# Embedding, magnitude and causal attention, then a top-2 mixture of experts

A Trainium2 kernel in raw Bass, and a series of changes to it. Each change is traced through the code, then its result is given.

The kernel works on 32 sequences of 128 tokens in 8 groups of 4, through passes of `PASS_SLOTS = 24` slots. In each pass the tensor, scalar and vector engines follow the same slot table: the front group's projections and scores, the back group's transposed probabilities and value products, and the preparation of a later group. Matmul fills go through a ring of 3 PSUM places, handed over by `ring_full` and taken back by `ring_free`, while named semaphores order the score banks, `probs` and the weights. The magnitude weights are split into high and low parts, and the causal weights replace them in the same tiles during `mag_last`. From the `tail` pass on the vector engine ranks the experts, one-hot matmuls build the slot map, the pool engine moves rows, and the expert layers and the combination write `out`.

## The inputs

The reference program's inputs, by name, type and shape:

~~~text
x: int32 [32, 128]
itok_BS_0_4999: int32 [32, 128]
mask_BS_i0_1: int32 [32, 128]
pos_BS: int32 [32, 128]
L0_tok_word_table: float32 [30522, 192]
L0_tok_domain_table: float32 [1250, 128]
L0_tok_pos_table: float32 [128, 192]
L0_tok_type_table: float32 [2, 192]
L0_tok_proj_w: float32 [192, 128]
L0_tok_proj_b: float32 [192]
L0_tok_ln_gamma: float32 [192]
L0_tok_ln_beta: float32 [192]
L0_attn_Wqr: float32 [192, 192]
L0_attn_Wqi: float32 [192, 192]
L0_attn_Wkr: float32 [192, 192]
L0_attn_Wki: float32 [192, 192]
L0_attn_Wv: float32 [192, 192]
L0_ffn_ln1_w: float32 [192]
L0_ffn_ln1_b: float32 [192]
L0_ffn_ln2_w: float32 [192]
L0_ffn_ln2_b: float32 [192]
L0_ffn_attn_qkv_w: float32 [192, 576]
L0_ffn_attn_qkv_b: float32 [576]
L0_ffn_attn_proj_w: float32 [192, 192]
L0_ffn_attn_proj_b: float32 [192]
L0_ffn_w_g: float32 [192, 8]
L0_ffn_exp_fc_w: float32 [8, 192, 768]
L0_ffn_exp_fc_b: float32 [8, 1, 768]
L0_ffn_exp_proj_w: float32 [8, 768, 192]
L0_ffn_exp_proj_b: float32 [8, 1, 192]
~~~

## The kernel

This version passes the check below. Parts that the changes do not touch are left out, as marked.

~~~python
from contextlib import ExitStack
import concourse.bass as bass
from concourse import mybir
F32 = mybir.dt.float32
F32R = mybir.dt.float32r
BF16 = mybir.dt.bfloat16
I32 = mybir.dt.int32
U32 = mybir.dt.uint32
ALU = mybir.AluOpType
ACT = mybir.ActivationFunctionType
AX = mybir.AxisListType
SEQS, SEQ, HID = 32, 128, 192
REST = HID - 128
TOKENS = SEQS * SEQ
HEADS, HEAD_DIM = 12, 16
GROUP = 4
GROUPS = SEQS // GROUP
BLOCKS = 3
JOBS = GROUP * BLOCKS
EXPERTS, TOPK, FF = 8, 2, 768
FF_CHUNKS = FF // 128
CAP = (TOPK * 5 * TOKENS) // (4 * EXPERTS)
CAP += CAP % 2
SLOTS = EXPERTS * CAP
CAP_TILES = CAP // 128
CHUNKS = [(0, 4), (4, 4), (8, 2)]
MASKED = -1.0e30
WORD_EPS, LN_EPS = 1e-12, 1e-5
PASS_SLOTS = 24
RING = 3
CAUSAL_BACK = list(range(JOBS))
MAGNITUDE_BACK = list(range(JOBS // 2)) + list(range(JOBS, JOBS + JOBS // 2))
def back_turns(slot, at):
    fills = [("probT", at.index(slot))] if slot in at else []
    return fills + [("ctx", s) for s in range(GROUP) if slot == at[3 * s + 2] + 2]
def back_fills_magnitude(slot):
    return back_turns(slot, MAGNITUDE_BACK)
def back_fills_causal(slot):
    fills = back_turns(slot, CAUSAL_BACK)
    for s in range(GROUP):
        fills += [("ctxT", s)] if slot == 3 * s + 5 else []
        fills += [("out", s)] if slot == 3 * s + 6 else []
        fills += [("zT", s)] if slot == 3 * s + 9 else []
    fills += [("logits", 0)] if slot == 19 else []
    fills += [("logitsT", 0)] if slot == 20 else []
    return fills
def projections(slot, count):
    return [("proj", k) for k in range(count) if max(0, k - 2) == slot]
def front_fills_magnitude(slot):
    return projections(slot, 9) + ([("value", slot - 19)] if 19 <= slot <= 20 else [])
def front_fills_causal(slot):
    return projections(slot, 6) + ([("value", 2 * (slot - 19) + k) for k in range(2)] if 19 <= slot <= 20 else [])
def prep_fills_embedding(slot):
    fills = [("domT", 0), ("domT", 1)] if slot == 12 else []
    fills += [("embed", 0), ("embed", 1)] if slot == 13 else []
    return fills + prep_fills(slot)
def prep_fills(slot):
    return [("xT", slot - 21)] if 21 <= slot <= 22 else []
class Phase:
    def __init__(self, sem, name, front, back, back_at, prep, values_per_fill):
        self.back_at = back_at
        self.front, self.back, self.prep, self.values_per_fill = front, back, prep, values_per_fill
# ... lines 63 to 75 left out
    def named(self, what):
        if what not in self.step:
            self.step[what] = self.sem(f"{self.name}_{what}")
        return self.step[what]
class Turn:
    def __init__(self, first, front=None, back=None, prep=None, loops=1):
        self.front, self.back, self.prep, self.first = front, back, prep, first
        self.by_slot = [[(role, f) for role, some in (("front", front), ("back", back), ("prep", prep)) if some
# ... lines 84 to 89 left out
        self.end = first + self.fills * loops
    def place(self, k, g):
        n = self.first + k
        return n % RING, n // RING + ((g - 1) * (self.fills // RING) if self.loops > 1 else 0)
    def groups(self, g):
        return [some and (some[0], g + some[1]) for some in (self.front, self.back, self.prep)]
# ... lines 96 to 104 left out
def tower_kernel(nc, ids, kinds, word_table, domain_table, pos_table, kind_rows, domain_w, mag_qk, mag_v,
                 causal_qk, causal_qk_b, causal_v, ln_cols, rows, out_w, gate_w, fc_w, fc_b, pj_w, pj_b, out):
    ctx = ExitStack()
    with ctx:
        def sb(name, shape, dt=F32):
            return ctx.enter_context(nc.sbuf_tensor(name, shape, dt))
        def pb(name, shape):
            return ctx.enter_context(nc.psum_tensor(name, shape, F32))
        def sem(name):
            return ctx.enter_context(nc.semaphore(name))
        token_in = nc.dram_tensor("token_in", [TOKENS, 256], F32, kind="Internal").ap()
        token_out = nc.dram_tensor("token_out", [TOPK * TOKENS, HID], F32, kind="Internal").ap()
# ... lines 117 to 195 left out
        LOW, HIGH = 128, SLOTS // 128
        PAIRS_AT_ONCE, HOT_RING = 4, 3
# ... lines 198 to 246 left out
        def raw_weights(m):
            place, n = (raw, 3 * 768) if m == 3 else (work, 2 * 768)
            return (place[:, 0:n].rearrange("p (c m n) -> p c m n", c=2, m=m),
                    place[:, n:n + 2 * HID].rearrange("p (c n) -> p c n", c=2))
# ... lines 251 to 257 left out
        OUT_RING = 5
        slot_y = z_t[:, :, :].rearrange("p c t -> p (c t)")[:, 0:OUT_RING * HID].rearrange(
            "p (t d) -> p t d", t=OUT_RING)
        TAKE_TILES, TAKE_RING = 4, 4
        taken = raw.rearrange("p (r k t d) -> p r k t d", r=TAKE_RING, k=TOPK, t=TAKE_TILES)
        ps_x = [ps_ring[:, 2, :], ps_ctx[:, :]]
        TURNS = [len(range(i, CAP_TILES // 2, 2)) for i in range(2)]
        def turn_place(e, m):
            return m % 2, e * TURNS[m % 2] + m // 2
# ... lines 267 to 292 left out
        FC_RING = 3
# ... lines 294 to 302 left out
        CONST = 13 * 16
        ZERO_FILLS = TOPK * TOKENS // 1024
        WARM = {slot: 4 if slot >= 20 else 2 for slot in range(JOBS + 2, PASS_SLOTS)}
        blk = ctx.enter_context(nc.Block())
        def apart(eng):
            eng.sem_inc(wait_ended, 1)
        @blk.sync
        def _(sp):
            n = 0
            def load(dst, src, done=const_loaded):
                sp.dma_start(dst, src).then_inc(done, 16)
            load(id_all[:, :, :], ids, ids_loaded)
            load(kind_i, kinds)
            load(kind_w[:, :], kind_rows)
            load(dom_w[:, :], domain_w)
            load(ln_c[:, :], ln_cols)
            for i in range(4):
                load(row_c[:, i, :], rows[i:i + 1, :].to_broadcast([128, HID]))
            load(o_w[:, 0, :], out_w[0:128, :])
            load(o_w[0:REST, 1, :], out_w[128:HID, :])
            load(g_w[:, 0, :], gate_w[0:128, :])
            load(g_w[0:REST, 1, :], gate_w[128:HID, :])
            load(qk_b[:, :], causal_qk_b)
            for w_src, v_src, done, after in ((mag_qk, mag_v, mag_w_loaded, None),
                                              (causal_qk, causal_v, cau_w_loaded, mag)):
                m = w_src.shape[1]
                raw_qk, raw_v = raw_weights(m)
                if after is not None:
                    sp.wait_ge(const_made, 1)
                    sp.wait_ge(mag.named("kinds_done"), 2)
                    for t in range(ZERO_FILLS):
                        sp.dma_start(token_out[1024 * t:1024 * (t + 1), :].rearrange("(k p) d -> p k d", p=128),
                                     zeros[:, :].unsqueeze(1).to_broadcast([128, 8, HID])
                                     ).then_inc(zero_filled, 16)
                    sp.wait_ge(mag.named("kinds_done"), GROUPS)
                load(raw_qk[:, 0, :, :], w_src[0:128, :, :], done)
                load(raw_qk[0:REST, 1, :, :], w_src[128:HID, :, :], done)
                load(raw_qk[REST:128, 1, :, :], w_src[128:HID, :, :], done)
                load(raw_v[:, 0, :], v_src[0:128, :], done)
                load(raw_v[0:REST, 1, :], v_src[128:HID, :], done)
                load(raw_v[REST:128, 1, :], v_src[128:HID, :], done)
            sp.dma_start(fc_bias[:, :, :], fc_b).then_inc(bias_loaded, 16)
            with sp.Fori(0, GROUPS, 1) as g:
                sp.wait_ge(z_kept, GROUP * g + GROUP + 2)
                rows_ = token_in[bass.ds(GROUP * 128 * g, GROUP * 128), :].rearrange("(t p) d -> p t d", p=128)
                tiles = xin[:, bass.ds(GROUP * g, GROUP), :]
                sp.dma_start(rows_[:, :, 0:HID], tiles).then_inc(rows_stored, 16)
                sp.dma_start(rows_[:, :, HID:256], tiles[:, :, 128:HID]).then_inc(rows_stored, 16)
            sp.wait_ge(cau.pv_done, JOBS * GROUPS + 2)
            for e in range(EXPERTS):
                sp.dma_start(pj_bias[:, e, :], pj_b[e:e + 1, :].to_broadcast([128, HID])).then_inc(bias_loaded, 16)
            with sp.Fori(0, EXPERTS // 2, 1) as r:
                for u in range(2):
                    e = r * 2 + u
                    sp.wait_ge(raw_split, e + 1)
                    for dst, rows_ in ((raw_fc[:, 0, :], slice(0, 128)), (raw_fc[0:REST, 1, :], slice(128, HID)),
                                       (raw_fc[REST:128, 1, :], slice(128, HID))):
                        sp.dma_start(dst, fc_w[bass.ds(e, 1), rows_, :].rearrange("e p n -> p (e n)")
                                     ).then_inc(raw_loaded, 16)
                    sp.wait_ge(hot_ready, 1)
                    sp.wait_ge(pj_used[u], r + 1)
                    sp.dma_start(pj_w_sb[:, u, :, :], pj_w[bass.ds(e, 1), :, :].rearrange(
                        "e (c p) n -> p (e c) n", p=128)).then_inc(pj_loaded[u], 16)
            for i in range(OUT_RING):
                sp.wait_ge(y_stored[i], 16 * EXPERTS * CAP_TILES // OUT_RING)
            for q in range(SEQS // TAKE_TILES):
                o = q % TAKE_RING
                if q >= TAKE_RING:
                    sp.wait_ge(token_done, TAKE_TILES * (q - TAKE_RING + 1))
                for k in range(TOPK):
                    row = k * TOKENS + 128 * TAKE_TILES * q
# ... lines 374 to 376 left out
        def _(pool):
            gp = nc.gpsimd
            gp.memset(zeros[:, :], 0.0).then_inc(const_made, 1)
            gp.memset(half[:, :], -0.5)
            gp.memset(kind_hot[:, :], 1.0)
# ... lines 382 to 389 left out
            gp.memset(one_f[:, :], 1.0)
            gp.memset(vals[:, :, :, :], 0.0).then_inc(const_made, 1)
            pool.wait_ge(const_made, 2)
            gp.affine_select(out=ident[:, :], in_=ident[:, :], compare_op=ALU.not_equal, fill=1.0, base=0,
                             pattern=[[-1, 128]], channel_multiplier=1)
            gp.affine_select(out=below[:, :], in_=below[:, :], compare_op=ALU.is_gt, fill=0.0, base=0,
                             pattern=[[1, 128]], channel_multiplier=-1)
            gp.affine_select(out=causal[:, :], in_=causal[:, :], compare_op=ALU.is_ge, fill=MASKED, base=0,
                             pattern=[[-1, 128]], channel_multiplier=1)
            gp.memset(vals[:, :, :, HEAD_DIM:HEAD_DIM + 1], 1.0).then_inc(ident_ready, 1)
            pool.wait_ge(ids_loaded, 16)
            def power(n, src, dst, eps, p, name, base):
                k = p.named(name + "_eps")
                gp.tensor_scalar(dst, src, eps, None, ALU.add).then_inc(k, 1)
                pool.wait_ge(k, n + 1)
                gp.tensor_tensor(dst, dst, half[:, 0:dst.shape[1]], ALU.pow).then_inc(p.named(name), 1)
            def gathers(g):
                pool.wait_ge(mag.named("emb_affine0"), g + 1)
                gp.tensor_copy(id_now[:, :, :], id_all[:, :, bass.ds(GROUP * g, GROUP)]).then_inc(id_copied, 1)
                pool.wait_ge(id_copied, g + 1)
                apart(pool)
# ... lines 411 to 423 left out
            def negate_max_roots(g):
                for s in range(GROUP):
                    pool.wait_ge(mag.named("max_root_done"), GROUP * g + s + 1)
                    apart(pool)
                    gp.tensor_scalar(neg_max[:, s, :], row_root[:, s, :], -1.0, None,
                                     ALU.mult).then_inc(mag.neg_max_done, 1)
            def take_row(u, t):
                c, (t0, nt) = next((c, at) for c, at in enumerate(CHUNKS) if at[0] <= t < sum(at))
# ... lines 432 to 440 left out
            def slots_at_hand(a, table, e, u, done):
                gp.tensor_copy(slots_now[:, u, a, :], table[:, bass.ds(e * CAP_TILES, CAP_TILES)]).then_inc(done, 1)
                pool.wait_ge(done, e + 1)
                apart(pool)
            def move_rows():
# ... lines 446 to 450 left out
                pool.wait_ge(map_ready, 2)
                pool.wait_ge(zero_filled, 16 * ZERO_FILLS)
                def expert(e, u, more):
                    if more:
# ... lines 455 to 469 left out
            def layer_norm_scales(g):
# ... lines 471 to 475 left out
                pool.wait_ge(cau.named("first_rstd"), n + 1)
                gp.tensor_tensor(rstd[:, 2, :], moments[:, :, 1], rstd[:, 0, :], ALU.mult).then_inc(k, 1)
                pool.wait_ge(k, 2 * n + 1)
                gp.tensor_tensor(rstd[:, 3, :], rstd[:, 2, :], rstd[:, 0, :], ALU.mult).then_inc(k, 1)
                pool.wait_ge(k, 2 * n + 2)
                apart(pool)
# ... lines 482 to 495 left out
            def one_pass(turn, number):
                front, back, prep = turn.groups(number)
                if back and back[0] is cau:
                    for s in range(GROUP):
                        z_scale(back[1], s)
                        keep_z(back[1], s)
                if prep and prep[0] is mag:
                    gathers(prep[1])
                    embedding_norms(prep[1])
                elif prep:
                    layer_norm_scales(prep[1])
                if front and front[0] is mag:
                    negate_max_roots(front[1])
# ... lines 509 to 524 left out
        def _(pe):
# ... lines 526 to 531 left out
            def transpose(dst, src, n=128):
                return pe.transpose(dst, src, ident[0:n, 0:n])
# ... lines 534 to 540 left out
            def taken_out(p, d, f, own):
                i, n = d[f]
                if i != own:
                    pe.wait_ge(ring_free[i], n + 2)
            def fill(p, g, f, place, d):
                i, n = place
                kind, s = f
# ... lines 548 to 574 left out
                elif kind == "embed":
                    taken_out(p, d, ("domT", s), i)
                    pe.wait_ge(p.named("kinds_done"), g + 2)
                    for t in (2 * s, 2 * s + 1):
                        o = HID * (t % 2)
# ... lines 580 to 605 left out
                elif kind == "probT":
                    pe.wait_ge(p.exp_done, JOBS * (g - 1) + s + 1)
                    for h in range(4):
                        last = transpose(dst[:, 128 * h:128 * h + 128], probs[:, s, h, :])
                elif kind == "ctx":
                    pe.wait_ge(p.ctx_copied, GROUP * (g - 1) + s + 2)
                    for b in range(BLOCKS):
                        last = transpose(dst[:, 128 * b:128 * b + 128], ctx_t[:, b, :])
                last.then_inc(ring_full[i], 1)
            def scores(p, g, j, d):
                s, b = divmod(j, 3)
                if j == 0:
                    taken_out(p, d, ("proj", 8 if p is mag else 5), None)
                for pair in range(2):
                    pe.wait_ge(p.scores_free, 2 * (JOBS * g + j) + pair + 1)
                    two = (2 * pair, 2 * pair + 1)
                    if p is mag:
                        for a, (q, k) in enumerate(((q_hi, k_hi), (q_lo, k_hi), (q_hi, k_lo))):
                            for h in two:
                                r = slice(32 * h, 32 * h + 32)
                                last = pe.matmul(ps_scores[:, h, 0:256], q[r, b, s, :],
                                                 k[r, b, s, :, :].rearrange("p m k -> p (m k)"),
                                                 start=(a == 0), stop=(a == 2))
                    else:
                        for h in two:
                            r = slice(32 * h, 32 * h + 32)
                            last = pe.matmul(ps_scores[:, h, 0:128], cau_q[r, b, s, :], cau_k[r, b, s, :],
                                             start=True, stop=True)
                    last.then_inc(p.scores_full, 1)
            def keep_clock(count):
                for _ in range(count):
                    pe.matmul(ps_ctx[:, :], w_hi[:, 0, 0, 0:128],
                              w_hi[:, 0, 0:2, :].rearrange("p m n -> p (m n)")[:, 0:512], start=True, stop=True)
            def values_product(p, gb, j, d):
                s, b = divmod(j, 3)
                i, n = d[("probT", j)]
                pe.wait_ge(ring_free[i], n + 2)
                if b == 0:
                    pe.wait_ge(p.ctx_copied, GROUP * gb + s + 1)
                for h in range(4):
                    last = pe.matmul(ps_ctx[32 * h:32 * h + 32, 128 * b:128 * b + 128],
                                     vals[:, s, 4 * b + h, :], prob_t[:, j % 2, h, :],
                                     start=True, stop=True, skip_group_check=True)
                last.then_inc(p.pv_done, 1)
            def one_pass(turn, number):
                front, back, prep = turn.groups(number)
                by_slot, places = turn.schedule(number)
                for slot in range(PASS_SLOTS):
                    if slot == 0 and back and back[0] is cau:
                        keep_clock(2)
                    for p, g, f in by_slot[slot]:
                        fill(p, g, f, places[f], places)
                    if back and slot - 1 in back[0].back_at:
                        values_product(*back, back[0].back_at.index(slot - 1), places)
                    if front and slot >= JOBS:
                        if front[0] is cau and slot >= (back[0].back_at[-1] + 3 if back else JOBS + 2):
                            keep_clock(WARM[slot])
                        scores(*front, slot - JOBS, places)
            pe.wait_ge(ident_ready, 1)
            pe.wait_ge(const_loaded, CONST)
            one_pass(lead, -1)
            pe.wait_ge(mag_w_split, 4)
            one_pass(mag_first, 0)
            with pe.Fori(1, GROUPS - 1, 1) as g:
                one_pass(mag_loop, g)
            one_pass(mag_last, GROUPS - 1)
            pe.wait_ge(cau_w_split, 2)
# ... lines 673 to 679 left out
            pe.matmul(ps_scores[:, 0, :], below[:, :], hots, start=True, stop=True)
            pe.matmul(ps_scores[:, 1, :], ones_b[:, :], hots, start=True, stop=True).then_inc(ranked, 1)
            chunks = TOPK * SEQS // PAIRS_AT_ONCE
            for q in range(chunks):
                pe.wait_ge(hots_made, q + 1)
                k, at = divmod(q, chunks // TOPK)
                for j in range(PAIRS_AT_ONCE):
# ... lines 687 to 742 left out
            def expert(r, u, more):
# ... lines 744 to 753 left out
                second_layer(r, u, e, 2)
                pe.transpose(ps_scores[0:32, 3, 0:128], ident[:, 0:32], ident[:, :]).then_inc(pj_used[u], 1)
            turn_x(0, 0)
            with pe.Fori(0, EXPERTS // 2 - 1, 1) as r:
# ... lines 758 to 762 left out
        def _(act):
            sc = nc.scalar
            def split_weights_high(loaded, done, m):
                act.wait_ge(loaded, 6 * 16)
                raw_qk, raw_v = raw_weights(m)
                sc.activation(w_hi[:, :, 0:m, :], raw_qk, ACT.Copy).then_inc(done, 1)
                sc.activation(v_hi[:, :, :], raw_v, ACT.Copy).then_inc(done, 1)
            def fill(p, f, place, d):
                i, n = place
                kind, s = f
                src = ps_ring[:, i, :]
                if kind in ("embed", "out", "logitsT", "probT", "ctx"):
                    return
                act.wait_ge(ring_full[i], n + 1)
                tok = slice(128 * s, 128 * s + 128)
                if kind == "xT":
                    two = slice(256 * s, 256 * s + 256)
                    by_chunk = src.rearrange("p (s c t) -> p c s t", s=2, c=2)
                    if p is mag:
                        sc.activation(x_hi[:, :, two].rearrange("p c (s t) -> p c s t", s=2), by_chunk,
                                      ACT.Copy).then_inc(p.high_done, 1)
                    else:
                        if s > 0:
                            fi, fn = d[("xT", s - 1)]
                            act.wait_ge(ring_free[fi], fn + 2)
                        for c in range(2):
                            last = sc.activation(x_full[:, c, :].rearrange("p (s t) -> p s t", s=2),
                                                 by_chunk[:, c, :, :], ACT.Identity, bias=ln_c[:, 2 + c:3 + c],
                                                 scale=ln_c[:, c:c + 1])
                        last.then_inc(p.high_done, 1)
                elif kind == "proj":
                    m, b = divmod(s, 3)
                    dst = q_hi[:, b, :, :] if m == 0 else k_hi[:, b, :, m - 1, :]
                    view = src.rearrange("p (s k) -> p s k", s=GROUP)
                    if p is mag:
                        sc.activation(dst, view, ACT.Copy).then_inc(p.high_done, 1)
                    else:
                        sc.activation((cau_q, cau_k)[m][:, b, :, :], view, ACT.Identity,
                                      bias=qk_b[:, s:s + 1]).then_inc(ring_free[i], 1)
                elif kind == "value":
                    if p is mag:
                        sc.activation(vals[:, 2 * s:2 * s + 2, :, 0:HEAD_DIM],
                                      src[:, 0:2 * HID].rearrange("p (s h d) -> p s h d", s=2, h=HEADS),
                                      ACT.Copy).then_inc(ring_free[i], 1)
                elif kind == "domT":
                    sc.activation(dom_t[:, 2 * s:2 * s + 2, :], src[:, 0:256].rearrange("p (s t) -> p s t", s=2),
                                  ACT.Copy).then_inc(ring_free[i], 1)
                elif kind == "ctxT":
                    sc.activation(ctxn_t, src[:, 0:256].rearrange("p (c t) -> p c t", c=2),
                                  ACT.Copy).then_inc(ring_free[i], 1)
                elif kind == "zT":
                    sc.activation(z_t[:, 0, tok], src[:, 0:128], ACT.Identity, bias=ln_c[:, 6:7],
                                  scale=ln_c[:, 4:5]).then_inc(z_used, 1)
                    sc.activation(z_t[0:REST, 1, tok], src[0:REST, 128:256], ACT.Identity,
                                  bias=ln_c[0:REST, 7:8], scale=ln_c[0:REST, 5:6]).then_inc(ring_free[i], 1)
                elif kind == "logits":
                    sc.activation(gate_t, src[0:EXPERTS, :],
                                  ACT.Copy).then_inc(ring_free[i], 1)
            def exps(p, gb, j):
                s, b = divmod(j, 3)
                if b == 0:
                    if p is cau:
                        act.wait_ge(cau.scores_free, 2 * (JOBS * gb + 3 * s + 3) + 2)
                    else:
                        act.wait_ge(mag.neg_max_done, GROUP * gb + s + 1)
                        act.wait_ge(mag.named("root_done"), JOBS * gb + 3 * s + 3)
                for h in range(4):
                    last = sc.activation(probs[:, j, h, :], probs[:, j, h, :], ACT.Exp,
                                         bias=neg_max[:, s, 4 * b + h:4 * b + h + 1],
                                         scale=1.0 if p is mag else -1.0)
                last.then_inc(p.exp_done, 1)
            early = {"mag": 0, "cau": 6}
            def squares(g, j):
                act.wait_ge(mag.max_done, JOBS * g + j + 1)
                for pair in range(2):
                    act.wait_ge(mag.scores_full, 2 * (JOBS * g + j) + pair + 1)
                    h = slice(2 * pair, 2 * pair + 2)
                    sc.activation(square[:, j % 2, h, :, :].rearrange("p h m k -> p h (m k)"),
                                  ps_scores[:, h, 0:256], ACT.Square).then_inc(mag.scores_free, 1)
            def roots(g, j):
                s, b = divmod(j, 3)
                act.wait_ge(mag.max_done, JOBS * g + j + 1 + 2)
                if b == 2:
                    sc.activation(row_root[:, s, :], row_max[:, s, :], ACT.Sqrt, scale=1.0 / HEAD_DIM
                                  ).then_inc(mag.named("max_root_done"), 1)
                sc.activation(probs[:, j, :, :], probs[:, j, :, :], ACT.Sqrt, scale=1.0 / HEAD_DIM
                              ).then_inc(mag.named("root_done"), 1)
            def copy_ctx(p, gb, s):
                act.wait_ge(p.pv_done, JOBS * gb + 3 * s + 3 + 2)
                sc.activation(ctx_t[:, :, :], ps_ctx[:, 0:384].rearrange("p (b q) -> p b q", b=3),
                              ACT.Copy).then_inc(p.ctx_copied, 1)
            def one_pass(turn, number):
                front, back, prep = turn.groups(number)
                by_slot, places = turn.schedule(number)
                for slot in range(PASS_SLOTS):
                    fills = list(by_slot[slot])
                    for turn_of in range(2):
                        if slot == 0 and back and front:
                            p, _, f = fills.pop(0)
                            fill(p, f, places[f], places)
                        if back and slot + turn_of in back[0].back_at and (turn_of or slot == 0):
                            j = back[0].back_at.index(slot + turn_of)
                            if j >= early[back[0].name]:
                                exps(*back, j)
                    for p, _, f in fills:
                        fill(p, f, places[f], places)
                    for s in range(GROUP):
                        if back and slot == back[0].back_at[3 * s + 2] + 1:
                            copy_ctx(*back, s)
                    if front and front[0] is cau and 17 <= slot < 17 + early["cau"]:
                        exps(*front, slot - 17)
                    if front and front[0] is mag and slot >= JOBS:
                        j = slot - JOBS
                        squares(front[1], j)
                        for k in range(JOBS - 2):
                            if slot == max(JOBS + 2 + k, 17 + k // 2):
                                roots(front[1], k)
                    if turn is mag_last and slot == 21:
                        split_weights_high(cau_w_loaded, cau_w_high, 2)
                if front and front[0] is mag:
                    roots(front[1], JOBS - 2)
                    roots(front[1], JOBS - 1)
            act.wait_ge(const_loaded, CONST)
            split_weights_high(mag_w_loaded, mag_w_high, 3)
            one_pass(lead, -1)
            one_pass(mag_first, 0)
            with act.Fori(1, GROUPS - 1, 1) as g:
# ... lines 890 to 898 left out
            for q in range(TOPK * SEQS // PAIRS_AT_ONCE):
                act.wait_ge(ones_made, q + 1)
                for j in range(PAIRS_AT_ONCE):
                    c = PAIRS_AT_ONCE * q + j
                    last = sc.activation(high_hot[:, q % HOT_RING, j, :], high_one[:, q % HOT_RING, j, :], ACT.Copy,
                                         scale=token_no[:, c:c + 1])
                last.then_inc(hots_made, 1)
            def expert_weights_high(e, u):
                act.wait_ge(raw_loaded, 48 * e + 48)
                apart(act)
                sc.activation(fc_hi[:, u, :, :], raw_fc, ACT.Copy).then_inc(fc_high, 1)
# ... lines 910 to 951 left out
            for t in range(0, SEQS, 4):
                act.wait_ge(token_done, t + 4)
                act.dma_start(out[t:t + 4].rearrange("t p d -> p t d"), resid[:, t:t + 4, :]).then_inc(out_stored, 16)
            act.wait_ge(out_stored, 16 * (SEQS // 4))
        @blk.vector
        def _(dve):
            ve = nc.vector
            f = lambda a: a.bitcast(F32)
            def split_weights_low(loaded, high, done, m):
                dve.wait_ge(loaded, 6 * 16)
                dve.wait_ge(high, 2)
                raw_qk, raw_v = raw_weights(m)
                ve.tensor_tensor(w_lo[:, :, 0:m, :], raw_qk, f(w_hi[:, :, 0:m, :]),
                                 ALU.subtract).then_inc(done, 1)
                ve.tensor_tensor(v_lo[:, :, :], raw_v, f(v_hi[:, :, :]), ALU.subtract).then_inc(done, 1)
            def negate_imaginary_keys():
                for w in (w_hi, w_lo):
                    v = w[:, :, 2, :].rearrange("p c (h x) -> p c h x", x=32)[:, :, :, 0:HEAD_DIM]
                    ve.tensor_scalar(v, f(v), -1.0, None, ALU.mult).then_inc(mag_w_split, 1)
            def fill(p, g, fl, place):
                i, n = place
                kind, s = fl
# ... lines 974 to 1054 left out
            def normalise_z(p, gb, s):
                t = GROUP * gb + s
                dve.wait_ge(p.named("z_rstd"), t + 1)
                dve.wait_ge(p.named("z_moments"), t + 1)
                dve.wait_ge(z_used, t + 1)
                dve.wait_ge(z_kept, t + 1)
                ve.tensor_scalar(z[:, s % 2, :], xin[:, t, :], z_moments[:, 0:1], rstd[:, 4, 0:1],
                                 ALU.subtract, ALU.mult).then_inc(z_ready, 1)
# ... lines 1063 to 1088 left out
            def lay_kinds(g):
                ve.tensor_scalar(kind_hot[0:2, :], kind_i[:, bass.ds(512 * g, 512)], kind_sc[:, 0:1],
                                 kind_sc[:, 1:2], ALU.mult, ALU.add).then_inc(mag.named("kinds_done"), 1)
# ... lines 1092 to 1106 left out
            def scale_tile(dst, src, s, r):
                return ve.tensor_scalar(dst, src, moments[:, s, 0:1], rstd[:, r, s:s + 1], ALU.subtract, ALU.mult)
            def dup_view(a):
                return a.unsqueeze(1).to_broadcast([128, 2, REST])
            def embedding_step(g, slot, places):
                tiles = resid[:, bass.ds(GROUP * g, GROUP), :]
                if slot == 11:
                    lay_kinds(g)
                elif slot == 12:
                    add_positions(g)
                elif slot == 14:
                    i, n = places[("embed", 1)]
                    dve.wait_ge(ring_free[i], n + 2)
                    apart(dve)
                    group_moments(mag, lambda s: got_word[:, s, :], g, "emb_moments")
                elif slot == 15:
                    dve.wait_ge(mag.named("emb_moments"), g + 1)
                    dve.wait_ge(mag.named("emb_rstd"), g + 1)
                    for s in range(GROUP):
                        last = scale_tile(got_word[:, s, :], got_word[:, s, :], s, 0)
                    last.then_inc(mag.named("emb_scaled"), 1)
                elif slot in (16, 17):
                    i_row, op, src = ((0, ALU.mult, got_word[:, :, :]), (1, ALU.add, tiles))[slot - 16]
                    dve.wait_ge(mag.named("emb_affine0" if i_row else "emb_scaled"), g + 1 + i_row)
                    ve.tensor_tensor(tiles, src, row_c[:, i_row, :].unsqueeze(1).to_broadcast([128, GROUP, HID]),
                                     op).then_inc(mag.named(f"emb_affine{i_row}"), 1)
                elif slot == 18:
                    dve.wait_ge(mag.named("emb_affine1"), g + 1)
                    apart(dve)
                    group_moments(mag, lambda s: resid[:, GROUP * g + s, :], g, "x_moments")
                elif slot in (19, 20):
                    if slot == 19:
                        dve.wait_ge(mag.named("x_moments"), g + 1)
                        dve.wait_ge(mag.named("x_rstd"), g + 1)
                    for s in (2 * (slot - 19), 2 * (slot - 19) + 1):
                        t = GROUP * g + s
                        scale_tile(xn[:, s, 0:128], resid[:, t, 0:128], s, 1)
                        scale_tile(xn[:, s, 128:256].rearrange("p (c d) -> p c d", c=2),
                                   dup_view(resid[:, t, 128:HID]), s, 1).then_inc(mag.x_ready, 1)
            def causal_input_step(g, slot):
# ... lines 1147 to 1166 left out
                elif slot in (19, 20):
# ... lines 1168 to 1170 left out
                    for s in (2 * (slot - 19), 2 * (slot - 19) + 1):
# ... lines 1172 to 1174 left out
                        ve.tensor_scalar(xn[:, s, 128:256].rearrange("p (c d) -> p c d", c=2),
                                         dup_view(xin[:, t, 128:HID]), r, None, ALU.mult).then_inc(cau.x_ready, 1)
            count = [0]
            def step(ins):
                count[0] += 1
                ins.then_inc(route, 1)
                dve.wait_ge(route, count[0])
            def order_experts(first, end):
                for t in range(first, end):
                    last = ve.max(best[:, t, :], logits[:, t, :])
                step(last)
                for t in range(first, end):
                    last = ve.max_index(best_at[:, t, :], best[:, t, :], logits[:, t, :])
                step(last)
            def one_pass(turn, number):
                front, back, prep = turn.groups(number)
                by_slot, places = turn.schedule(number)
                for slot in range(PASS_SLOTS):
                    if turn is tail and slot == 19:
                        i, n = cau_last.schedule(number - 1)[1][("logitsT", 0)]
                        dve.wait_ge(ring_free[i], n + 2)
                        order_experts(0, SEQS - GROUP)
                    for p, g, fl in by_slot[slot]:
                        fill(p, g, fl, places[fl])
                    if back and back[0] is cau and slot >= 7 and (slot - 7) % 3 == 0 and (slot - 7) // 3 < GROUP:
                        normalise_z(*back, (slot - 7) // 3)
                    if front and slot >= JOBS:
                        maxima(*front, slot - JOBS)
                    if turn is mag_last and slot == 21:
                        split_weights_low(cau_w_loaded, cau_w_high, cau_w_split, 2)
                    if prep and prep[0] is mag:
                        embedding_step(prep[1], slot, places)
                    elif prep:
                        causal_input_step(prep[1], slot)
            def route_tokens():
                for i in range(RING):
                    dve.wait_ge(ring_free[i], (tail.end - i - 1) // RING + 1 + 1)
                order_experts(SEQS - GROUP, SEQS)
                ve.tensor_tensor(gap[:, 0, :], best[:, :, 1], best[:, :, 0], ALU.subtract).then_inc(gap_ready, 1)
                step(ve.tensor_copy(choice[:, :, :], best_at[:, :, 0:TOPK].rearrange("p t k -> p k t")))
                chosen = choice[:, :, :].rearrange("p k t -> p (k t)")
                pairs = TOPK * SEQS
                dve.wait_ge(number_made, 1)
                ve.tensor_tensor(hot[:, :, :], number[:, 0:EXPERTS].unsqueeze(1).to_broadcast([128, pairs, EXPERTS]),
                                 chosen.unsqueeze(2).to_broadcast([128, pairs, EXPERTS]),
                                 ALU.is_equal).then_inc(hot_ready, 1)
                dve.wait_ge(ranked, 1)
                dve.wait_ge(hot_ready, 1)
# ... lines 1223 to 1243 left out
                step(ve.tensor_copy(low, low_i))
                step(ve.tensor_copy(high, high_i))
                for q in range(pairs // PAIRS_AT_ONCE):
                    if q >= HOT_RING:
                        dve.wait_ge(hots_used, q - HOT_RING + 1)
                    some = slice(PAIRS_AT_ONCE * q, PAIRS_AT_ONCE * (q + 1))
                    ve.tensor_tensor(low_hot[:, q % HOT_RING, :, :],
                                     number.unsqueeze(1).to_broadcast([128, PAIRS_AT_ONCE, LOW]),
                                     low[:, some].unsqueeze(2).to_broadcast([128, PAIRS_AT_ONCE, LOW]), ALU.is_equal)
                    ve.tensor_tensor(high_one[:, q % HOT_RING, :, :],
                                     number[:, 0:HIGH].unsqueeze(1).to_broadcast([128, PAIRS_AT_ONCE, HIGH]),
                                     high[:, some].unsqueeze(2).to_broadcast([128, PAIRS_AT_ONCE, HIGH]),
                                     ALU.is_equal).then_inc(ones_made, 1)
                dve.wait_ge(hots_used, pairs // PAIRS_AT_ONCE)
                second, token, empty = (of_slot[:, i, :] for i in range(3))
                step(ve.tensor_copy(second, ps_scores[:, 3, 0:HIGH]))
                step(ve.tensor_tensor(token, second, ps_scores[:, 2, 0:HIGH], ALU.add))
                ve.tensor_scalar(slot_src[:, :], token, -1.0, 0.0, ALU.add, ALU.max).then_inc(map_ready, 1)
                step(ve.tensor_scalar(second, second, 0.0, float(TOKENS), ALU.is_gt, ALU.mult))
                step(ve.tensor_scalar(empty, token, 0.0, float(4 * TOKENS), ALU.is_equal, ALU.mult))
                step(ve.tensor_tensor(token, token, second, ALU.add))
                step(ve.tensor_tensor(token, token, empty, ALU.add))
                ve.tensor_scalar(slot_dst[:, :], token, -1.0, None, ALU.add).then_inc(map_ready, 1)
                dve.wait_ge(gap_exp, 1)
                step(ve.tensor_scalar(gap[:, 2, :], gap[:, 1, :], 1.0, None, ALU.add))
# ... lines 1269 to 1318 left out
            def combine():
                for t in range(SEQS + 1):
                    if t < SEQS:
                        q, at = divmod(t, TAKE_TILES)
                        dve.wait_ge(rows_taken[q % TAKE_RING], 16 * TOPK * (q // TAKE_RING + 1))
                        ve.scalar_tensor_tensor(out=resid[:, t, :], in0=taken[:, q % TAKE_RING, 0, at, :],
                                                scalar=weight[:, 0, t:t + 1], in1=resid[:, t, :],
                                                op0=ALU.mult, op1=ALU.add).then_inc(first_added, 1)
                    if t > 0:
                        b = t - 1
                        q, at = divmod(b, TAKE_TILES)
                        dve.wait_ge(first_added, b + 1)
                        ve.scalar_tensor_tensor(out=resid[:, b, :], in0=taken[:, q % TAKE_RING, 1, at, :],
                                                scalar=weight[:, 1, b:b + 1], in1=resid[:, b, :],
                                                op0=ALU.mult, op1=ALU.add).then_inc(token_done, 1)
            dve.sem_inc(raw_split, 1)
            dve.sem_inc(mag.max_done, 2)
# ... lines 1336 to 1338 left out
            dve.wait_ge(ident_ready, 1)
            dve.wait_ge(const_loaded, CONST)
            split_weights_low(mag_w_loaded, mag_w_high, mag_w_split, 3)
            dve.wait_ge(mag_w_split, 2)
# ... lines 1343 to 1348 left out
            one_pass(bridge, 0)
            dve.wait_ge(mag.ctx_done, SEQS)
            with dve.Fori(1, GROUPS - 1, 1) as g:
                one_pass(cau_loop, g)
# ... lines 1353 to 1358 left out
def kernel(**inputs):
# ... lines 1360 to 1364 left out
    def by_head(a):
        return a.reshape(HID, HEADS, HEAD_DIM)
# ... lines 1367 to 1400 left out
    args = [nc.dram_tensor(name, list(a.shape), mybir.dt.from_np(a.dtype), kind="ExternalInput").ap()
            for name, a in arrays.items()]
    out = nc.dram_tensor("out", [SEQS, SEQ, HID], F32, kind="ExternalOutput").ap()
# ... lines 1404 to 1407 left out
~~~

## The check

Each version is built for the chip and then run in the instruction-level simulator with its race detector on. The run must end, and the outputs must be finite and agree with the reference within bounds. A version can fail by a data race (a PSUM bank conflict among them), a semaphore race, a deadlock, NaN or inf, wrong values, a read of memory that it has not written, or a refusal by the build. The simulator fills memory that was never written with NaN and refuses most reads of bytes that still belong to an earlier tile.

## Change 1, to the kernel above

~~~diff
--- before.py
+++ after.py
@@ -29,7 +29,7 @@
 PASS_SLOTS = 24
 RING = 3
 CAUSAL_BACK = list(range(JOBS))
-MAGNITUDE_BACK = list(range(JOBS // 2)) + list(range(JOBS, JOBS + JOBS // 2))
+MAGNITUDE_BACK = list(range(4)) + list(range(JOBS, 2 * JOBS - 4))
 def back_turns(slot, at):
     fills = [("probT", at.index(slot))] if slot in at else []
     return fills + [("ctx", s) for s in range(GROUP) if slot == at[3 * s + 2] + 2]
@@ -47,9 +47,9 @@
 def projections(slot, count):
     return [("proj", k) for k in range(count) if max(0, k - 2) == slot]
 def front_fills_magnitude(slot):
-    return projections(slot, 9) + ([("value", slot - 19)] if 19 <= slot <= 20 else [])
+    return projections(slot, 9) + ([("value", 0), ("value", 1)] if slot == 21 else [])
 def front_fills_causal(slot):
-    return projections(slot, 6) + ([("value", 2 * (slot - 19) + k) for k in range(2)] if 19 <= slot <= 20 else [])
+    return projections(slot, 6) + ([("value", 2 * (slot - 21) + k) for k in range(2)] if 21 <= slot <= 22 else [])
 def prep_fills_embedding(slot):
     fills = [("domT", 0), ("domT", 1)] if slot == 12 else []
     fills += [("embed", 0), ("embed", 1)] if slot == 13 else []
@@ -612,7 +612,7 @@
                     for b in range(BLOCKS):
                         last = transpose(dst[:, 128 * b:128 * b + 128], ctx_t[:, b, :])
                 last.then_inc(ring_full[i], 1)
-            def scores(p, g, j, d):
+            def scores(p, g, j, d, slot):
                 s, b = divmod(j, 3)
                 if j == 0:
                     taken_out(p, d, ("proj", 8 if p is mag else 5), None)
@@ -620,6 +620,7 @@
                     pe.wait_ge(p.scores_free, 2 * (JOBS * g + j) + pair + 1)
                     two = (2 * pair, 2 * pair + 1)
                     if p is mag:
+                        keep_clock(2 if slot >= 20 else 1, ps_scores[:, 2 * pair, :])
                         for a, (q, k) in enumerate(((q_hi, k_hi), (q_lo, k_hi), (q_hi, k_lo))):
                             for h in two:
                                 r = slice(32 * h, 32 * h + 32)
@@ -632,9 +633,9 @@
                             last = pe.matmul(ps_scores[:, h, 0:128], cau_q[r, b, s, :], cau_k[r, b, s, :],
                                              start=True, stop=True)
                     last.then_inc(p.scores_full, 1)
-            def keep_clock(count):
+            def keep_clock(count, place=ps_ctx[:, :]):
                 for _ in range(count):
-                    pe.matmul(ps_ctx[:, :], w_hi[:, 0, 0, 0:128],
+                    pe.matmul(place, w_hi[:, 0, 0, 0:128],
                               w_hi[:, 0, 0:2, :].rearrange("p m n -> p (m n)")[:, 0:512], start=True, stop=True)
             def values_product(p, gb, j, d):
                 s, b = divmod(j, 3)
@@ -660,7 +661,7 @@
                     if front and slot >= JOBS:
                         if front[0] is cau and slot >= (back[0].back_at[-1] + 3 if back else JOBS + 2):
                             keep_clock(WARM[slot])
-                        scores(*front, slot - JOBS, places)
+                        scores(*front, slot - JOBS, places, slot)
             pe.wait_ge(ident_ready, 1)
             pe.wait_ge(const_loaded, CONST)
             one_pass(lead, -1)
@@ -860,10 +861,9 @@
                         if slot == 0 and back and front:
                             p, _, f = fills.pop(0)
                             fill(p, f, places[f], places)
-                        if back and slot + turn_of in back[0].back_at and (turn_of or slot == 0):
-                            j = back[0].back_at.index(slot + turn_of)
-                            if j >= early[back[0].name]:
-                                exps(*back, j)
+                        j = slot + turn_of
+                        if back and j < JOBS and j >= early[back[0].name] and (turn_of or slot == 0):
+                            exps(*back, j)
                     for p, _, f in fills:
                         fill(p, f, places[f], places)
                     for s in range(GROUP):
@@ -874,10 +874,9 @@
                     if front and front[0] is mag and slot >= JOBS:
                         j = slot - JOBS
                         squares(front[1], j)
-                        for k in range(JOBS - 2):
-                            if slot == max(JOBS + 2 + k, 17 + k // 2):
-                                roots(front[1], k)
-                    if turn is mag_last and slot == 21:
+                        if j >= 2:
+                            roots(front[1], j - 2)
+                    if turn is mag_last and slot == 22:
                         split_weights_high(cau_w_loaded, cau_w_high, 2)
                 if front and front[0] is mag:
                     roots(front[1], JOBS - 2)
@@ -1200,7 +1199,7 @@
                         normalise_z(*back, (slot - 7) // 3)
                     if front and slot >= JOBS:
                         maxima(*front, slot - JOBS)
-                    if turn is mag_last and slot == 21:
+                    if turn is mag_last and slot == 22:
                         split_weights_low(cau_w_loaded, cau_w_high, cau_w_split, 2)
                     if prep and prep[0] is mag:
                         embedding_step(prep[1], slot, places)
~~~

The change respaces the magnitude back jobs, moves value fills, roots and the causal weight split, and adds `keep_clock` matmuls into `ps_scores` before magnitude scores. Two things are to be checked: whether each `probs` and `vals` region is rewritten only after `probT` and `values_product` have read its old contents, and whether every `keep_clock` read of `w_hi` is ordered against the writes of `split_weights_high`.

`MAGNITUDE_BACK` now puts back jobs 4 to 11 at slots 12 to 19, so `probT` of such a job j is issued at slot 8 + j, and the front's scores for region j at slot 12 + j. The last `values_product` falls at slot 20, the magnitude `value` fills at 21, the causal ones at 21 and 22. Matmuls complete in program order (the Trainium skill, "TensorE: Matmul & The Clock Gate"), so `scores_full` and `ring_full` cover the old reads of `probs` and `vals`. That place holds.

In `mag_last` the scalar engine's slot 22 runs `squares` of job 10, `roots` of job 8, then `split_weights_high`, which writes `w_hi`. At slot 23 the tensor engine's `keep_clock` reads `w_hi` for job 11. Its wait, 2 * (84 + 11) + 0 + 1 = 191 on `scores_free`, is met by increments up to `squares` of job 10, all ahead of the split. Of the tensor engine's work, the split in turn has waited for nothing later than `scores_full` of job 10, 190. Read and write are unordered.

A chip's scores would be unharmed: `start=(a == 0)` overwrites columns 0:256, all that `squares` reads. The race detector still refuses it.

Verdict: it fails with a data race.

Result: the version failed with a data race.

~~~text
RaceCondition: Single-core race (core 0)
READ(w_hi) without proper synchronization with prior op WRITE(w_hi) which is Activation instruction #805, but this READ is only synchronized with Activation instructions through #801.
Prior Instruction I-5801 : ACT Activation wait:S[cau_w_loaded]>=96 out=[dt.float32r@w_hi_set:[[2304, 128], [1152, 2], [1, 768]]] in=[dt.float32@work_set:[[4096, 128], [1, 1536]], 0, 1, 0] func=ActivationFunctionType.Copy  update:S[cau_w_high]++1
Current Instruction I-2529 :  PE Matmult wait:S[mag_scores_free]>=191 out=[dt.float32@ps_scores_set:[[2048, 128], [1, 512]]] in=[dt.float32r@w_hi_set:[[2304, 128], [1, 512]], dt.float32r@w_hi_set:[[2304, 128], [1, 128]]] start_tensor_calc=True stop_tensor_calc=True tile_size=(128, 128) tile_position=(0, 0) 
~~~

## Change 2, to the kernel above

~~~diff
--- before.py
+++ after.py
@@ -29,7 +29,7 @@
 PASS_SLOTS = 24
 RING = 3
 CAUSAL_BACK = list(range(JOBS))
-MAGNITUDE_BACK = list(range(JOBS // 2)) + list(range(JOBS, JOBS + JOBS // 2))
+MAGNITUDE_BACK = list(range(4)) + list(range(JOBS, 2 * JOBS - 4))
 def back_turns(slot, at):
     fills = [("probT", at.index(slot))] if slot in at else []
     return fills + [("ctx", s) for s in range(GROUP) if slot == at[3 * s + 2] + 2]
@@ -47,9 +47,9 @@
 def projections(slot, count):
     return [("proj", k) for k in range(count) if max(0, k - 2) == slot]
 def front_fills_magnitude(slot):
-    return projections(slot, 9) + ([("value", slot - 19)] if 19 <= slot <= 20 else [])
+    return projections(slot, 9) + ([("value", 0), ("value", 1)] if slot == 21 else [])
 def front_fills_causal(slot):
-    return projections(slot, 6) + ([("value", 2 * (slot - 19) + k) for k in range(2)] if 19 <= slot <= 20 else [])
+    return projections(slot, 6) + ([("value", 2 * (slot - 21) + k) for k in range(2)] if 21 <= slot <= 22 else [])
 def prep_fills_embedding(slot):
     fills = [("domT", 0), ("domT", 1)] if slot == 12 else []
     fills += [("embed", 0), ("embed", 1)] if slot == 13 else []
@@ -612,7 +612,7 @@
                     for b in range(BLOCKS):
                         last = transpose(dst[:, 128 * b:128 * b + 128], ctx_t[:, b, :])
                 last.then_inc(ring_full[i], 1)
-            def scores(p, g, j, d):
+            def scores(p, g, j, d, slot):
                 s, b = divmod(j, 3)
                 if j == 0:
                     taken_out(p, d, ("proj", 8 if p is mag else 5), None)
@@ -620,6 +620,7 @@
                     pe.wait_ge(p.scores_free, 2 * (JOBS * g + j) + pair + 1)
                     two = (2 * pair, 2 * pair + 1)
                     if p is mag:
+                        keep_clock(0 if slot >= 20 else 0, ps_scores[:, 2 * pair, :])
                         for a, (q, k) in enumerate(((q_hi, k_hi), (q_lo, k_hi), (q_hi, k_lo))):
                             for h in two:
                                 r = slice(32 * h, 32 * h + 32)
@@ -632,9 +633,9 @@
                             last = pe.matmul(ps_scores[:, h, 0:128], cau_q[r, b, s, :], cau_k[r, b, s, :],
                                              start=True, stop=True)
                     last.then_inc(p.scores_full, 1)
-            def keep_clock(count):
+            def keep_clock(count, place=ps_ctx[:, :]):
                 for _ in range(count):
-                    pe.matmul(ps_ctx[:, :], w_hi[:, 0, 0, 0:128],
+                    pe.matmul(place, w_hi[:, 0, 0, 0:128],
                               w_hi[:, 0, 0:2, :].rearrange("p m n -> p (m n)")[:, 0:512], start=True, stop=True)
             def values_product(p, gb, j, d):
                 s, b = divmod(j, 3)
@@ -660,7 +661,7 @@
                     if front and slot >= JOBS:
                         if front[0] is cau and slot >= (back[0].back_at[-1] + 3 if back else JOBS + 2):
                             keep_clock(WARM[slot])
-                        scores(*front, slot - JOBS, places)
+                        scores(*front, slot - JOBS, places, slot)
             pe.wait_ge(ident_ready, 1)
             pe.wait_ge(const_loaded, CONST)
             one_pass(lead, -1)
@@ -860,10 +861,9 @@
                         if slot == 0 and back and front:
                             p, _, f = fills.pop(0)
                             fill(p, f, places[f], places)
-                        if back and slot + turn_of in back[0].back_at and (turn_of or slot == 0):
-                            j = back[0].back_at.index(slot + turn_of)
-                            if j >= early[back[0].name]:
-                                exps(*back, j)
+                        j = slot + turn_of
+                        if back and j < JOBS and j >= early[back[0].name] and (turn_of or slot == 0):
+                            exps(*back, j)
                     for p, _, f in fills:
                         fill(p, f, places[f], places)
                     for s in range(GROUP):
@@ -874,10 +874,9 @@
                     if front and front[0] is mag and slot >= JOBS:
                         j = slot - JOBS
                         squares(front[1], j)
-                        for k in range(JOBS - 2):
-                            if slot == max(JOBS + 2 + k, 17 + k // 2):
-                                roots(front[1], k)
-                    if turn is mag_last and slot == 21:
+                        if j >= 2:
+                            roots(front[1], j - 2)
+                    if turn is mag_last and slot == 22:
                         split_weights_high(cau_w_loaded, cau_w_high, 2)
                 if front and front[0] is mag:
                     roots(front[1], JOBS - 2)
@@ -1200,7 +1199,7 @@
                         normalise_z(*back, (slot - 7) // 3)
                     if front and slot >= JOBS:
                         maxima(*front, slot - JOBS)
-                    if turn is mag_last and slot == 21:
+                    if turn is mag_last and slot == 22:
                         split_weights_low(cau_w_loaded, cau_w_high, cau_w_split, 2)
                     if prep and prep[0] is mag:
                         embedding_step(prep[1], slot, places)
~~~

The change respaces the magnitude back jobs, moves value fills, exponentials, roots and the causal weight split, and adds `keep_clock` calls with count zero to magnitude scores. Two things are to be checked: whether the split at slot 22 overwrites `w_hi` and `v_hi` only after their last magnitude reads, and whether `probs` and `vals` are rewritten only after `probT` and `values_product` have read them.

In `mag_last` the scalar engine reaches `split_weights_high` in slot 22. The `proj` fills stand in slots 0 to 6 and both `value` fills in slot 21; for each, its own `fill` first runs `act.wait_ge(ring_full[i], n + 1)`, raised by the fill's last matmul. The weights' magnitude reads are therefore finished. `keep_clock(0 if slot >= 20 else 0, ...)` loops over `range(0)` and issues nothing, so scores at slots 22 and 23 read no `w_hi`. Its calls for a causal front or back come in later passes, behind `pe.wait_ge(cau_w_split, 2)`.

Back jobs 4 to 11 now have `probT` at slots 12 to 19 and `values_product` at 13 to 20. The magnitude `value` fills follow at 21, the causal ones at 21 and 22. Matmuls complete in program order (the Trainium skill, "TensorE: Matmul & The Clock Gate"), so the `ring_full` wait before the copy into `vals` covers the old products. For region j of `probs`, `probT` at slot 8 + j (slot j for the first four) precedes the front's scores at 12 + j; `squares` waits for those, and `roots` rewrites the region at 14 + j (after the last slot for regions 10 and 11); the left-out `maxima` is called at 12 + j for the same scores.

Verdict: it passes the check.

Result: the version passed the check.

## Change 3, on top of change 2

~~~diff
--- before.py
+++ after.py
@@ -328,12 +328,6 @@
                 m = w_src.shape[1]
                 raw_qk, raw_v = raw_weights(m)
                 if after is not None:
-                    sp.wait_ge(const_made, 1)
-                    sp.wait_ge(mag.named("kinds_done"), 2)
-                    for t in range(ZERO_FILLS):
-                        sp.dma_start(token_out[1024 * t:1024 * (t + 1), :].rearrange("(k p) d -> p k d", p=128),
-                                     zeros[:, :].unsqueeze(1).to_broadcast([128, 8, HID])
-                                     ).then_inc(zero_filled, 16)
                     sp.wait_ge(mag.named("kinds_done"), GROUPS)
                 load(raw_qk[:, 0, :, :], w_src[0:128, :, :], done)
                 load(raw_qk[0:REST, 1, :, :], w_src[128:HID, :, :], done)
@@ -341,6 +335,12 @@
                 load(raw_v[:, 0, :], v_src[0:128, :], done)
                 load(raw_v[0:REST, 1, :], v_src[128:HID, :], done)
                 load(raw_v[REST:128, 1, :], v_src[128:HID, :], done)
+                if after is None:
+                    sp.wait_ge(const_made, 1)
+                    for t in range(ZERO_FILLS):
+                        sp.dma_start(token_out[1024 * t:1024 * (t + 1), :].rearrange("(k p) d -> p k d", p=128),
+                                     zeros[:, :].unsqueeze(1).to_broadcast([128, 8, HID])
+                                     ).then_inc(zero_filled, 16)
             sp.dma_start(fc_bias[:, :, :], fc_b).then_inc(bias_loaded, 16)
             with sp.Fori(0, GROUPS, 1) as g:
                 sp.wait_ge(z_kept, GROUP * g + GROUP + 2)
@@ -397,7 +397,7 @@
             gp.affine_select(out=causal[:, :], in_=causal[:, :], compare_op=ALU.is_ge, fill=MASKED, base=0,
                              pattern=[[-1, 128]], channel_multiplier=1)
             gp.memset(vals[:, :, :, HEAD_DIM:HEAD_DIM + 1], 1.0).then_inc(ident_ready, 1)
-            pool.wait_ge(ids_loaded, 16)
+            pool.wait_ge(const_loaded, CONST)
             def power(n, src, dst, eps, p, name, base):
                 k = p.named(name + "_eps")
                 gp.tensor_scalar(dst, src, eps, None, ALU.add).then_inc(k, 1)
~~~

The change issues the `token_out` zero fills right after the magnitude weight loads, and has the pool engine wait on `const_loaded` instead of `ids_loaded`. Two things are to be checked: whether the zero fills read `zeros` after its memset and land before `move_rows` writes `token_out`, and whether the copy from `id_all` in `gathers` is ordered after the load that fills `id_all`.

The pool's `gp.memset(zeros[:, :], 0.0)` carries the first increment of `const_made`, and `sp.wait_ge(const_made, 1)` stands ahead of the fills. That memset waits for nothing from the sync engine, so the earlier wait closes no circle. `ZERO_FILLS` is 8192 // 1024 = 8, and each fill adds 16. `move_rows` still holds `pool.wait_ge(zero_filled, 16 * ZERO_FILLS)`, 128, the full sum, ahead of its experts. Dropping `kinds_done` >= 2 moves the fills earlier and leaves both orders intact.

`id_all` is the first load on the sync queue, counted on `ids_loaded`; 13 constant loads follow on the same queue. `pool.wait_ge(const_loaded, CONST)` asks for 208, all thirteen. Four of them fill `row_c` across 128 partitions from a source broadcast to 128, so each uses 16 DMA engines. By the Trainium skill, "DMA: Bandwidth & Descriptors", an engine's increment is a strongly ordered write that lands only after every earlier write from that engine. All 16 increments of a `row_c` load thus imply that every share of `id_all` has landed. The copy in `gathers` reads it behind that wait.

Verdict: it passes the check.

Result: the version passed the check.
